# A change to a kernel

A Trainium2 kernel in raw Bass. Each change is traced through the code before it is run; then its result is given, and at the end why.

## The inputs

The reference program's inputs, by name, type and shape:

~~~text
x: float32 [625, 256]
src: int32 [20625]
dst: int32 [20625]
edge_weight: float32 [20625]
L0_gnn_W1: float32 [256, 256]
L0_gnn_b1: float32 [256]
L0_gnn_g1: float32 [256]
L0_gnn_be1: float32 [256]
L0_gnn_W2: float32 [256, 256]
L0_gnn_b2: float32 [256]
L0_gnn_g2: float32 [256]
L0_gnn_be2: float32 [256]
L0_gnn_eps: float32 [1]
L0_mix_Wqkv: float32 [768, 256]
L0_mix_bqkv: float32 [768]
L0_mix_Wproj: float32 [256, 256]
L0_mix_bproj: float32 [256]
L0_mix_temperature: float32 [1, 8, 1, 1]
L0_ffn_gate_w: float32 [256, 8]
L0_ffn_gate_b: float32 [8]
L0_ffn_W1: float32 [8, 256, 512]
L0_ffn_b1: float32 [8, 512]
L0_ffn_W2: float32 [8, 512, 256]
L0_ffn_b2: float32 [8, 256]
~~~

## The kernel

This version passes the check below. Parts that the changes do not touch are left out, as marked.

~~~python
from contextlib import ExitStack
import concourse.bass as bass
from concourse import mybir
F32 = mybir.dt.float32
BF16 = mybir.dt.bfloat16
F16 = mybir.dt.float16
I32 = mybir.dt.int32
ALU = mybir.AluOpType
ACT = mybir.ActivationFunctionType
AX = mybir.AxisListType
RMAX = bass.bass_isa.ReduceOp.max
N = 625
H, D = 8, 32
D1 = D + 1
C = 256
NT, R = 5, 125
KC = C // 128
HALF = 313
NP = 2 * HALF
E = 20625
NX, HID = 8, 512
MC = HID // 128
LN_EPS = 1e-5
GROUP = 7
GROUPS = 3
TILES_REG = GROUP * GROUPS
REGIONS = H
TILES = TILES_REG * REGIONS
REAL_TILES = -(-E // 128)
STEP = 81
WIN = 18
BEFORE = 6
KEYS = WIN * NT
TILE_OFF = [(j * 128 * N) // E for j in range(TILES_REG)]
REG_NODES = TILE_OFF[-1] + WIN
REG_COLS = REG_NODES * NT
AW = STEP * (REGIONS - 1) + REG_NODES
COL = {n: i for i, n in enumerate(["gb1", "gb1_", "gg1", "gg1_", "gbe1", "gbe1_",
                                   "gb2", "gb2_", "gg2", "gg2_", "gbe2", "gbe2_"])}
COL_FB1 = 12
COLS = COL_FB1 + NX * MC
ROW_BQKV, ROW_BPROJ, ROW_GB, ROW_TEMP, ROW_EPS = 0, 768, 1024, 1032, 1040
ROWS = 1041
CST_ID, CST_IOTA, CST_KEY = 0, 128, 256
CST_RANK = CST_KEY + TILES
CST_DST = CST_RANK + NX
CSTS = CST_DST + N
SCALE2 = float(D) ** 0.5
SCALE = float(D) ** 0.25
SHIFT = SCALE2
REST = 2.0 * (float(D) - 0.5 * SCALE2 * SCALE2)
def graph_layer(nc, x, esrc, edst, ew, cst, cols, rows, wqkvT, wprojT, gw1, gw2, gatew, fw1, fw2, fb2, out):
    with ExitStack() as ctx:
        def sb(name, shape, dt=F32):
            return ctx.enter_context(nc.sbuf_tensor(name, shape, dt))
        def sem(name):
            return ctx.enter_context(nc.semaphore(name))
        ps = ctx.enter_context(nc.psum_tensor("ps", [128, 8, 512], F32))
        ps16 = ps[:, :, :].bitcast(F16)
        TS = R + 1
        x_sb = sb("x_sb", [R, NT, C])
        cst_sb = sb("cst_sb", [128, CSTS])
        cols_sb = sb("cols_sb", [128, COLS])
# ... lines 64 to 70 left out
        gw2_sb = sb("gw2_sb", [128, KC, C])
        gatew_sb = sb("gatew_sb", [128, KC, NX])
        fb2_sb = sb("fb2_sb", [NX, C])
        fw1_sb = sb("fw1_sb", [128, 2, KC, HID])
        fw2_sb = sb("fw2_sb", [128, 2, MC, C])
        ident = cst_sb[:, CST_ID:CST_ID + 128]
        iota = cst_sb[:, CST_IOTA:CST_IOTA + 128]
        ident16 = sb("ident16", [128, 128], F16)
# ... lines 79 to 86 left out
        ones = sb("ones", [128, 32])
        rest_c = sb("rest_c", [128, R])
        zeros = sb("zeros", [128, 512], BF16)
# ... lines 90 to 97 left out
        any_p = sb("any_p", [128, 1])
        any_all = sb("any_all", [128, 1])
        flag = sb("flag", [128, 1], I32)
        oh_src = sb("oh_src", [128, GROUPS, GROUP, R])
        oh_key = sb("oh_key", [128, GROUPS, GROUP, KEYS])
        oh_dst = sb("oh_dst", [128, GROUPS, GROUP, KEYS])
        A = sb("A", [R, NT, AW])
        full_dst = oh_key[:, 0:1].rearrange("p g q k -> p (g q k)")
        full_src = sb("full_src", [128, R])
        in_chunk = sb("in_chunk", [128, TILES])
        qk = sb("qk", [R, NT, 2 * C])
        v1 = sb("v1", [R, NT, H, D1])
        ss = sb("ss", [R, NT, 2 * H])
        nrm = sb("nrm", [R, NT, 2 * H])
        qT = sb("qT", [128, H, NP], F16)
        kT = sb("kT", [128, H, NP], F16)
        work = sb("work", [128, 2 * NT * NP])
        sq = work[0:R, 0:NT * 2 * C].rearrange("p (t c) -> p t c", t=NT)
        split = work[0:R, 0:NT * 4 * C].bitcast(F16).rearrange("p (t a h s d) -> p t a h s d", t=NT, a=2, h=H, s=4)
        P = work[0:R, :].rearrange("p (s k n) -> p s k n", s=2, k=NT)
        act_h = work[:, 0:2 * MC * NP].rearrange("p (s m n) -> p s m n", s=2, m=MC)
        temp = sb("temp", [128, 2])
        vrest = sb("vrest", [R, H * D1])
        ysum = sb("ysum", [R, 2, NT, D1])
# ... lines 122 to 134 left out
        acc = sb("acc", [R, NT, C])
        x2n = y
        x2T = xnT
        prob = sb("prob", [R, NT, NX])
        red = sb("red", [R, NT])
        rank1 = sb("rank1", [R, NT, NX])
        top1 = sb("top1", [R, NT, NX])
        rest = sb("rest", [R, NT, NX])
        top2 = sb("top2", [R, NT, NX])
        cw = sb("cw", [R, NT, NX])
        cwe = sb("cwe", [R, NX, NT])
        cwT = sb("cwT", [NX, N])
        cst_in, rows_in, cols_in, edges_in = (sem(n) for n in ("cst_in", "rows_in", "cols_in", "edges_in"))
        x_in = [sem(f"x_in{t}") for t in range(NT)]
        wqkv_in, wsmall_in = sem("wqkv_in"), sem("wsmall_in")
        fw_in = [sem("fw_in0"), sem("fw_in1")]
        out_done = sem("out_done")
        consts_set = sem("consts_set")
        dve_step = sem("dve_step")
        ln_var, ln_std, xn_ready = sem("ln_var"), sem("ln_std"), sem("xn_ready")
# ... lines 155 to 164 left out
        adj_zeroed, adj_ready, chunk_set = sem("adj_zeroed"), sem("adj_ready"), sem("chunk_set")
        scores_ready, squares_ready, pv_done, head_step, y_ready, yT_ps, yT_ready = (
            sem(n) for n in ("scores_ready", "squares_ready", "pv_done", "head_step", "y_ready", "yT_ps", "yT_ready"))
# ... lines 168 to 172 left out
        x2n_ready, x2T_ps, x2T_ready = sem("x2n_ready"), sem("x2T_ps"), sem("x2T_ready")
        gate_ps, logits_ready, exp_ready, cw_ready = sem("gate_ps"), sem("logits_ready"), sem("exp_ready"), sem("cw_ready")
        cwT_ps, cwT_ready, bias_ps = sem("cwT_ps"), sem("cwT_ready"), sem("bias_ps")
        up_ps, gelu_ready, down_ps, down_added = sem("up_ps"), sem("gelu_ready"), sem("down_ps"), sem("down_added")
        MIX = (2, 3, 6, 7, 2)
        block = ctx.enter_context(nc.Block())
        @block.sync
        def _(sp):
            for t in range(NT):
                sp.dma_start(x_sb[:, t, :], x[t * R:(t + 1) * R, :]).then_inc(x_in[t], 16)
            sp.dma_start(src_i[:, :], esrc[:, :]).then_inc(edges_in, 16)
            sp.dma_start(dst_i[:, :], edst[:, :]).then_inc(edges_in, 16)
            sp.dma_start(w_sb[:, :], ew[:, :]).then_inc(edges_in, 16)
            sp.dma_start(wqkv_sb[:, :, :], wqkvT.rearrange("(k p) n -> p k n", p=128)).then_inc(wqkv_in, 16)
            sp.dma_start(cols_sb[:, :], cols[:, :]).then_inc(cols_in, 16)
            for dst, src in ((wproj_sb, wprojT), (gw1_sb, gw1), (gw2_sb, gw2), (gatew_sb, gatew)):
                sp.dma_start(dst[:, :, :], src.rearrange("(k p) n -> p k n", p=128)).then_inc(wsmall_in, 16)
            sp.dma_start(fb2_sb[:, :], fb2[:, :]).then_inc(wsmall_in, 16)
            for s in range(2):
                sp.dma_start(fw1_sb[:, s], fw1[s].rearrange("(k p) n -> p k n", p=128)).then_inc(fw_in[s], 16)
                sp.dma_start(fw2_sb[:, s], fw2[s].rearrange("(k p) n -> p k n", p=128)).then_inc(fw_in[s], 16)
            with sp.Fori(0, NX // 2 - 1) as i:
                for s in range(2):
                    sp.wait_ge(down_ps, (i * 2 + s + 1) * NT)
                    w1 = fw1[bass.ds(i * 2 + 2 + s, 1)].rearrange("e (k p) n -> p (e k) n", p=128)
                    w2 = fw2[bass.ds(i * 2 + 2 + s, 1)].rearrange("e (k p) n -> p (e k) n", p=128)
                    sp.dma_start(fw1_sb[:, s], w1).then_inc(fw_in[s], 16)
                    sp.dma_start(fw2_sb[:, s], w2).then_inc(fw_in[s], 16)
            for t in range(NT):
                sp.wait_ge(down_added, NX * NT + t + 1)
                sp.dma_start(out[t * R:(t + 1) * R, :], acc[:, t, :]).then_inc(out_done, 16)
            sp.wait_ge(out_done, 16 * NT)
        @block.gpsimd
        def _(pool):
            nc.gpsimd.memset(A[:, :, :], 0.0).then_inc(adj_zeroed, 1)
            for t in range(NT):
                pool.wait_ge(lo_ready, t + 1)
                nc.gpsimd.tensor_copy(split[:, t, 0, :, 2, :], split[:, t, 0, :, 1, :])
                nc.gpsimd.tensor_copy(split[:, t, 1, :, 3, :], split[:, t, 1, :, 1, :]).then_inc(split_ready, 1)
            pool.wait_ge(edges_in, 48)
            with pool.Fori(0, H // 2) as i:
                for n in range(2 * GROUPS):
                    g = n % GROUPS
                    pool.wait_ge(key_ready, i * (2 * GROUPS) + (n + 1))
                    pool.wait_ge(group_free, i * (2 * GROUPS) + (n + 1))
                    wt = w_sb[:, bass.ds(i * (2 * TILES_REG) + n * GROUP, GROUP)]
                    nc.gpsimd.tensor_tensor(oh_dst[:, g], oh_key[:, g], wt.unsqueeze(2).to_broadcast([128, GROUP, KEYS]),
                                            ALU.mult).then_inc(dst_ready, 1)
            pool.wait_ge(any_ready, 1)
            nc.gpsimd.partition_all_reduce(any_all[:, :], any_p[:, :], 128, RMAX).then_inc(flag_max, 1)
        @block.scalar
        def _(act):
            act.dma_start(cst_sb[:, :], cst[:, :]).then_inc(cst_in, 16)
            act.dma_start(rows_sb[:, :], rows.partition_broadcast(128)).then_inc(rows_in, 16)
            act.wait_ge(consts_set, 8)
            act.wait_ge(ln_var, 1)
            nc.scalar.activation(std[0:R, :], mv[0:R, :, 1], ACT.Sqrt, bias=eps_c[0:R, :]).then_inc(ln_std, 1)
            for t in range(NT):
                act.wait_ge(xT_ps, t + 1)
                nc.scalar.copy(xnT[:, :, t * R:(t + 1) * R],
                               ps[:, 2 + t % 2, 0:KC * R].rearrange("p (m r) -> p m r", m=KC)).then_inc(xT_ready, 1)
            for t in range(NT):
                act.wait_ge(qkv_ready, t + 1)
                nc.scalar.activation(sq[:, t, :], qk[:, t, :], ACT.Square).then_inc(sq_ready, 1)
            act.wait_ge(ss_ready, 1)
            nc.scalar.activation(nrm[:, :, 0:H], ss[:, :, 0:H], ACT.Sqrt, scale=SCALE2).then_inc(nrm_ready, 1)
            nc.scalar.activation(nrm[:, :, H:2 * H], ss[:, :, H:2 * H], ACT.Sqrt).then_inc(nrm_ready, 1)
            for t in range(NT):
                act.wait_ge(qk_normed, t + 1)
                for a in range(2):
                    nc.scalar.copy(split[:, t, a, :, 0::3 - a, :][:, :, 0:2],
                                   qk[:, t, a * C:(a + 1) * C].rearrange("p (h d) -> p h d", d=D)
                                   .unsqueeze(2).to_broadcast([R, H, 2, D])).then_inc(hi_ready, 1)
            for t in range(NT):
                act.wait_ge(qkT_ps, t + 1)
                for a, buf in ((0, qT), (1, kT)):
                    bank = ps16[:, 2 * (t % 2) + a, 0:H * TS].rearrange("p (h r) -> p h r", h=H)
                    nc.scalar.copy(buf[:, :, t * R:(t + 1) * R], bank[:, :, 0:R]).then_inc(qkT_ready, 1)
            act.wait_ge(rows_in, 16)
            with act.Fori(0, H // 2) as i:
                for s in range(2):
                    nc.scalar.copy(temp[0:R, s:s + 1],
                                   rows_sb[0:R, bass.ds(i * 2 + (ROW_TEMP + s), 1)]).then_inc(temp_ready, 1)
                    act.wait_ge(temp_ready, i * 2 + (s + 1))
                    act.wait_ge(pv_done, i * 2 + (s + 1))
# ... lines 258 to 263 left out
            def y_out():
                for t in range(NT):
                    act.wait_ge(yT_ps, t + 1)
                    nc.scalar.copy(yT[:, :, t * R:(t + 1) * R],
                                   ps[:, 2 + t % 2, 0:KC * R].rearrange("p (m r) -> p m r", m=KC)).then_inc(yT_ready, 1)
            def linear_out(layer):
                for m in range(KC):
                    act.wait_ge(lin_ps, layer * KC + m + 1)
                    if layer == 1 and m == 0:
                        act.wait_ge(bn_ready, 1)
                    b = cols_sb[:, (COL["gb1"] if layer == 0 else COL["gb2"]) + m:][:, 0:1]
                    nc.scalar.activation(hT[:, m, :].rearrange("p (a n) -> p a n", a=2), ps[:, 4 * m:4 * m + 2, 0:HALF],
                                         ACT.Identity, bias=b).then_inc(lin_ready, 1)
            def bn_std(layer):
                act.wait_ge(bvar_ready, layer + 1)
                nc.scalar.activation(bstd[:, :], bmv[:, :, 1], ACT.Sqrt, bias=eps_c[:, :]).then_inc(bstd_ready, 1)
            act.wait_ge(cols_in, 16)
            y_out()
            linear_out(0)
            bn_std(0)
            linear_out(1)
            bn_std(1)
            act.wait_ge(ln_var, 2)
            nc.scalar.activation(std[0:R, :], mv[0:R, :, 1], ACT.Sqrt, bias=eps_c[0:R, :]).then_inc(ln_std, 1)
            for t in range(NT):
                act.wait_ge(x2T_ps, t + 1)
                nc.scalar.copy(x2T[:, :, t * R:(t + 1) * R],
                               ps[:, t % 2, 0:KC * R].rearrange("p (m r) -> p m r", m=KC)).then_inc(x2T_ready, 1)
            act.wait_ge(logits_ready, 1)
            nc.scalar.activation(prob[:, :, :], prob[:, :, :], ACT.Exp).then_inc(exp_ready, 1)
            with act.Fori(0, NX // 2) as i:
                for s in range(2):
                    for m in range(MC):
                        g = s * MC + m
                        act.wait_ge(up_ps, i * (2 * MC) + g + 1)
                        b = cols_sb[:, bass.ds(i * (2 * MC) + (COL_FB1 + g), 1)]
                        nc.scalar.activation(act_h[:, s, m, :].rearrange("p (a n) -> p a n", a=2),
                                             ps[:, 2 * (m % 2):2 * (m % 2) + 2, 0:HALF],
                                             ACT.Gelu, bias=b).then_inc(gelu_ready, 1)
        @block.vector
        def _(dve):
            steps = [0]
            def then(ins):
                steps[0] += 1
                ins.then_inc(dve_step, 1)
                dve.wait_ge(dve_step, steps[0])
            nc.vector.memset(eps_c[:, :], LN_EPS).then_inc(consts_set, 1)
            nc.vector.memset(zeros[:, :], 0.0).then_inc(consts_set, 1)
            nc.vector.memset(shift_c[:, :], SHIFT).then_inc(consts_set, 1)
            nc.vector.memset(ones[:, :], 1.0).then_inc(consts_set, 1)
            nc.vector.memset(rest_c[:, :], REST).then_inc(consts_set, 1)
            for buf in (xnT, qT):
                nc.vector.memset(buf[:, :, N:NP], 0.0).then_inc(consts_set, 1)
            nc.vector.memset(v1[:, :, :, D:D1].rearrange("p t h o -> p t (h o)"), 1.0).then_inc(consts_set, 1)
            dve.wait_ge(consts_set, 8)
            def row_norm(src, dst, ready, layer):
                for t in range(NT):
# ... lines 321 to 329 left out
                for t in range(NT):
                    nc.vector.tensor_scalar(dst[:, t, :], src[:, t, :], mv[0:R, t, 0:1], rstd[0:R, t:t + 1],
                                            ALU.subtract, ALU.mult).then_inc(ready, 1)
            row_norm(x_sb, xn, xn_ready, 0)
            dve.wait_ge(edges_in, 48)
            dve.wait_ge(cst_in, 16)
            nc.vector.tensor_copy(ident16[:, :], ident)
            nc.vector.tensor_copy(srcf[:, :], src_i[:, :])
            then(nc.vector.tensor_copy(dstf[:, :], dst_i[:, :]))
            then(nc.vector.tensor_scalar(chunk[:, :], srcf[:, :], float(R), None, ALU.is_ge))
            for c in range(2, NT):
# ... lines 341 to 348 left out
            nc.vector.tensor_tensor(w_out[:, :], out_win[:, :], w_sb[:, :], ALU.mult)
            nc.vector.reduce_max(any_p[:, :], out_win[:, 0:REAL_TILES], AX.X).then_inc(any_ready, 1)
            dve.wait_ge(rows_in, 16)
            for t in range(NT):
# ... lines 353 to 355 left out
                nc.vector.tensor_tensor(v1[:, t, :, 0:D],
                                        ps[0:R, 5 + 2 * (t % 2), 0:256].rearrange("p (h d) -> p h d", d=D),
                                        rows_sb[0:R, ROW_BQKV + 512:ROW_BQKV + 768].rearrange("p (h d) -> p h d", d=D),
                                        ALU.add).then_inc(qkv_ready, 1)
            for t in range(NT):
                dve.wait_ge(sq_ready, t + 1)
# ... lines 362 to 380 left out
            def add_region(i, r):
                dve.wait_ge(region_ps, i * 2 + (r + 1))
                dve.wait_ge(region_added, i * 2 + (r + 2))
                span = A[:, :, bass.ds(i * (2 * STEP) + r * STEP, REG_NODES)]
                nc.vector.tensor_tensor(span, span, ps[0:R, r, 0:REG_COLS].rearrange("p (d c) -> p c d", c=NT),
                                        ALU.add).then_inc(region_added, 1)
# ... lines 387 to 445 left out
            def aggregate():
                for m in range(KC):
                    dve.wait_ge(agg_ps, m + 1)
                    nc.vector.scalar_tensor_tensor(gT[:, m, :].rearrange("p (a n) -> p a n", a=2),
                                                   xnT[:, m, :].rearrange("p (a n) -> p a n", a=2), eps1[:, :],
                                                   ps[:, 4 * m:4 * m + 2, 0:HALF], ALU.mult, ALU.add).then_inc(agg_ready, 1)
# ... lines 452 to 476 left out
            for t in range(NT):
                dve.wait_ge(mix_ps, t + 1)
                nc.vector.tensor_tensor(acc[:, t, :], acc[:, t, :], ps[0:R, MIX[t], 0:C],
                                        ALU.add).then_inc(mix_added, 1)
            dve.wait_ge(mix_added, NT)
            row_norm(acc, x2n, x2n_ready, 1)
# ... lines 483 to 486 left out
            def per_row(op_out, a, b, op):
                then(nc.vector.tensor_tensor(op_out, a, b[:, :].unsqueeze(2).to_broadcast([R, NT, NX]), op))
# ... lines 489 to 496 left out
            def first_max(src, dst):
                then(nc.vector.tensor_reduce(red[:, :], src[:, :, :], AX.X, ALU.max))
                per_row(rank1[:, :, :], src[:, :, :], red, ALU.is_equal)
                then(nc.vector.tensor_tensor(rank1[:, :, :], rank1[:, :, :], rank, ALU.mult))
                then(nc.vector.tensor_reduce(red[:, :], rank1[:, :, :], AX.X, ALU.max))
                per_row(dst[:, :, :], rank1[:, :, :], red, ALU.is_equal)
            first_max(prob, top1)
            then(nc.vector.scalar_tensor_tensor(rest[:, :, :], top1[:, :, :], -2.0, prob[:, :, :], ALU.mult, ALU.add))
            first_max(rest, top2)
            then(nc.vector.tensor_tensor(top1[:, :, :], top1[:, :, :], top2[:, :, :], ALU.add))
            then(nc.vector.tensor_tensor(cw[:, :, :], top1[:, :, :], prob[:, :, :], ALU.mult))
            nc.vector.tensor_copy(cwe[:, :, :], cw[:, :, :].rearrange("p t e -> p e t")).then_inc(cw_ready, 1)
            dve.wait_ge(cwT_ps, 1)
            nc.vector.tensor_copy(cwT[:, 0:4 * R], ps[0:NX, 7, 0:4 * R])
            nc.vector.tensor_copy(cwT[:, 4 * R:N], ps[0:NX, 6, 0:R]).then_inc(cwT_ready, 1)
            for t in range(NT):
                dve.wait_ge(bias_ps, t + 1)
                nc.vector.tensor_tensor(acc[:, t, :], acc[:, t, :],
                                        ps[0:R, 4 + t % 4, 0:C], ALU.add).then_inc(down_added, 1)
            with dve.Fori(0, NX // 2) as i:
                for s in range(2):
                    for t in range(NT):
                        dve.wait_ge(down_ps, i * (2 * NT) + (s * NT + t + 1))
                        wcol = cwe[:, :, :].rearrange("p e t -> p (e t)")[:, bass.ds(i * (2 * NT) + (s * NT + t), 1)]
                        nc.vector.scalar_tensor_tensor(acc[:, t, :], ps[0:R, 4 + t % 4, 0:C],
                                                       wcol, acc[:, t, :], ALU.mult, ALU.add).then_inc(down_added, 1)
        @block.tensor
        def _(pe):
            pe.sem_inc(group_free, GROUPS)
            pe.sem_inc(region_added, 2)
            pe.sem_inc(squares_ready, 2)
            pe.sem_inc(pv_done, 2)
            pe.sem_inc(gelu_ready, 2)
            pe.wait_ge(cst_in, 16)
            pe.wait_ge(consts_set, 8)
            for t in range(NT):
                pe.wait_ge(xn_ready, t + 1)
# ... lines 534 to 567 left out
            def scores(i, s, kt):
                u = s * NT + kt
                pe.wait_ge(squares_ready, i * (2 * NT) + (u + 1))
                head = i * 2 + s
                for a in range(2):
                    last = nc.tensor.matmul(ps[0:R, 2 + 2 * (u % 2) + a, 0:HALF],
                                            kT_flat[:, bass.ds(head * NP + kt * R, R)],
                                            qT_flat[:, bass.ds(head * NP + a * HALF, HALF)], start=True, stop=True)
                last.then_inc(scores_ready, 1)
# ... lines 577 to 585 left out
            def weigh(i, s):
                pe.wait_ge(squares_ready, i * (2 * NT) + ((s + 1) * NT + 2))
                for qt in range(NT):
                    for kt in range(NT):
                        last = nc.tensor.matmul(ps[0:R, 6 + s, qt * D1:(qt + 1) * D1], P[:, s, kt, qt * R:(qt + 1) * R],
                                                v1_flat[:, bass.ds(kt * (H * D1) + (i * 2 + s) * D1, D1)],
                                                start=(kt == 0), stop=(kt == NT - 1))
                last.then_inc(pv_done, 1)
# ... lines 594 to 652 left out
            def mix_attention(t):
                for k in range(KC):
                    nc.tensor.matmul(ps[0:R, MIX[t], 0:C], yT[:, k, t * R:(t + 1) * R], wproj_sb[:, k, :],
                                     start=(k == 0), stop=False, skip_group_check=True)
            def mix_gin(t):
                for m in range(KC):
                    last = nc.tensor.matmul(ps[0:R, MIX[t], m * 128:(m + 1) * 128], gT[:, m, t * R:(t + 1) * R], ident,
                                            start=False, stop=(m == KC - 1), skip_group_check=True)
                last.then_inc(mix_ps, 1)
# ... lines 662 to 687 left out
            for t in range(NT):
                pe.wait_ge(x2n_ready, t + 1)
                if t >= 2:
                    pe.wait_ge(x2T_ready, t - 1)
# ... lines 692 to 698 left out
                    last = nc.tensor.matmul(ps[0:R, 7, t * NX:(t + 1) * NX], x2T[:, k, t * R:(t + 1) * R],
                                            gatew_sb[:, k, :], start=(k == 0), stop=(k == KC - 1))
            last.then_inc(gate_ps, 1)
            pe.wait_ge(cw_ready, 1)
            for t in range(NT):
                o = ps[0:NX, 7, t * R:(t + 1) * R] if t < 4 else ps[0:NX, 6, 0:R]
                last = nc.tensor.transpose(o, cw[:, t, :], ident[0:R, 0:R])
            last.then_inc(cwT_ps, 1)
            pe.wait_ge(cwT_ready, 1)
            for t in range(NT):
                if t == 4:
                    pe.wait_ge(down_added, 1)
                nc.tensor.matmul(ps[0:R, 4 + t % 4, 0:C], cwT[:, t * R:(t + 1) * R],
                                 fb2_sb[:, :], start=True, stop=True).then_inc(bias_ps, 1)
            with pe.Fori(0, NX // 2) as i:
                for s in range(2):
                    pe.wait_ge(fw_in[s], i * 32 + 32)
                    for m in range(MC):
                        g = s * MC + m
                        pe.wait_ge(gelu_ready, i * (2 * MC) + (g + 1))
                        for k in range(KC):
                            for a in range(2):
                                last = nc.tensor.matmul(ps[:, 2 * (m % 2) + a, 0:HALF],
                                                        fw1_sb[:, s, k, m * 128:(m + 1) * 128],
                                                        x2T[:, k, a * HALF:(a + 1) * HALF],
                                                        start=(k == 0), stop=(k == KC - 1))
                        last.then_inc(up_ps, 1)
                    pe.wait_ge(gelu_ready, i * (2 * MC) + ((s + 1) * MC + 2))
                    for t in range(NT):
                        if t == 0 or t == 4:
                            pe.wait_ge(down_added, i * (2 * NT) + (s * NT + NT + t // 4))
                        for k in range(MC):
                            last = nc.tensor.matmul(ps[0:R, 4 + t % 4, 0:C],
                                                    act_h[:, s, k, t * R:(t + 1) * R], fw2_sb[:, s, k, :],
                                                    start=(k == 0), stop=(k == MC - 1))
                        last.then_inc(down_ps, 1)
def kernel(**inputs):
    import numpy as np
    import concourse.bacc as bacc
    from concourse.bass_utils import run_bass_kernel_spmd
    a = {k: np.asarray(v) for k, v in inputs.items()}
    f32 = np.float32
    def edge_tiles(v, fill):
        pad = np.full(TILES * 128, fill, v.dtype)
        pad[:E] = v
        return np.ascontiguousarray(pad.reshape(TILES, 128).T)
    cst = np.zeros((128, CSTS), f32)
    cst[:, CST_ID:CST_ID + 128] = np.eye(128, dtype=f32)
    cst[:, CST_IOTA:CST_IOTA + 128] = np.arange(128, dtype=f32)
    first = [STEP * (t // TILES_REG) + TILE_OFF[t % TILES_REG] for t in range(TILES)]
    cst[:, CST_KEY:CST_KEY + TILES] = np.array([NT * (BEFORE - f) for f in first], f32)
    cst[:, CST_RANK:CST_RANK + NX] = np.arange(NX, 0, -1, dtype=f32)
    cst[:, CST_DST:CST_DST + N] = np.arange(N, dtype=f32)
    def by_partition(v):
        return v.reshape(-1, 128).T
    cols = np.concatenate([by_partition(a["L0_gnn_" + k]) for k in ("b1", "g1", "be1", "b2", "g2", "be2")]
                          + [by_partition(a["L0_ffn_b1"].reshape(-1))], axis=1)
    rows = np.concatenate([a["L0_mix_bqkv"], a["L0_mix_bproj"], a["L0_ffn_gate_b"],
                           a["L0_mix_temperature"].reshape(-1), a["L0_gnn_eps"]])
    arrays = {
        "x": a["x"], "esrc": edge_tiles(a["src"], 0), "edst": edge_tiles(a["dst"], N - 1),
        "ew": edge_tiles(a["edge_weight"], 0), "cst": cst, "cols": cols, "rows": rows,
        "wqkvT": a["L0_mix_Wqkv"].T, "wprojT": a["L0_mix_Wproj"].T, "gw1": a["L0_gnn_W1"], "gw2": a["L0_gnn_W2"],
        "gatew": a["L0_ffn_gate_w"], "fw1": a["L0_ffn_W1"], "fw2": a["L0_ffn_W2"], "fb2": a["L0_ffn_b2"],
    }
    arrays = {k + "_dram": np.ascontiguousarray(v) for k, v in arrays.items()}
    nc = bacc.Bacc("TRN2", target_bir_lowering=False, num_devices=1)
    args = [nc.dram_tensor(k, v.shape, mybir.dt.from_np(v.dtype), kind="ExternalInput").ap() for k, v in arrays.items()]
    out = nc.dram_tensor("out_dram", (N, C), F32, kind="ExternalOutput").ap()
    graph_layer(nc, *args, out)
    r = run_bass_kernel_spmd(nc, [arrays], core_ids=[0])
    return r.results[0]["out_dram"]
~~~

## The check

Each version is built for the chip and then run in the instruction-level simulator with its race detector on. The run must end, and the outputs must be finite and agree with the reference within bounds. A version can fail by a data race, a semaphore race, a deadlock, NaN or inf, wrong values, a read of memory that it has not written, or a refusal by the build. The simulator fills memory that was never written with NaN and refuses most reads of bytes that still belong to an earlier tile. The race detector takes semaphore waits and drains, with what follows from them, as order. Queue order serves between TensorE's matmuls and transposes, except in the row-tile case below; on another engine it does not order a compute instruction's write after an earlier compute instruction's read, whatever the distance. It also counts as data races, when nothing orders them, two engines on one PSUM bank and 32-partition quadrant, reads included; two matmuls from different row tiles of one tiling mode into one bank and quadrant; and two Pool instructions in which different Q7 cores both read or both write the same 16 partitions, the cores being counted from each operand's start partition. A wait on an engine's compute instruction covers its earlier compute instructions. Most reads of SBUF or PSUM bytes last written under another tensor's name are refused, padding included.

## Change 1, to the kernel above

~~~diff
--- before.py
+++ after.py
@@ -20,6 +20,10 @@
 E = 20625
 NX, HID = 8, 512
 MC = HID // 128
+XTILES = (2 * N - NX) // 128 + NX
+XTILES_MIN = -(-2 * N // 128)
+SCRATCH = XTILES + 2
+EXPERT = KC * HID + MC * C
 LN_EPS = 1e-5
 GROUP = 7
 GROUPS = 3
@@ -44,7 +48,11 @@
 CST_ID, CST_IOTA, CST_KEY = 0, 128, 256
 CST_RANK = CST_KEY + TILES
 CST_DST = CST_RANK + NX
-CSTS = CST_DST + N
+CST_TRI = CST_DST + N
+CST_THR = CST_TRI + 128
+CST_LT = CST_THR + NT
+CST_G = CST_LT + NX * NX
+CSTS = CST_G + XTILES
 SCALE2 = float(D) ** 0.5
 SCALE = float(D) ** 0.25
 SHIFT = SCALE2
@@ -71,8 +79,9 @@
         gw2_sb = sb("gw2_sb", [128, KC, C])
         gatew_sb = sb("gatew_sb", [128, KC, NX])
         fb2_sb = sb("fb2_sb", [NX, C])
-        fw1_sb = sb("fw1_sb", [128, 2, KC, HID])
-        fw2_sb = sb("fw2_sb", [128, 2, MC, C])
+        arena = sb("arena", [128, max(NX * EXPERT, 2 * EXPERT + 2 * NT * NP + TILES_REG * (R + 2 * KEYS))])
+        W_WORK = 2 * EXPERT
+        W_OH = W_WORK + 2 * NT * NP
         ident = cst_sb[:, CST_ID:CST_ID + 128]
         iota = cst_sb[:, CST_IOTA:CST_IOTA + 128]
         ident16 = sb("ident16", [128, 128], F16)
@@ -98,9 +107,10 @@
         any_p = sb("any_p", [128, 1])
         any_all = sb("any_all", [128, 1])
         flag = sb("flag", [128, 1], I32)
-        oh_src = sb("oh_src", [128, GROUPS, GROUP, R])
-        oh_key = sb("oh_key", [128, GROUPS, GROUP, KEYS])
-        oh_dst = sb("oh_dst", [128, GROUPS, GROUP, KEYS])
+        ohs = arena[:, W_OH:W_OH + TILES_REG * (R + 2 * KEYS)]
+        oh_src = ohs[:, 0:TILES_REG * R].rearrange("p (g q r) -> p g q r", g=GROUPS, q=GROUP)
+        oh_key = ohs[:, TILES_REG * R:TILES_REG * (R + KEYS)].rearrange("p (g q k) -> p g q k", g=GROUPS, q=GROUP)
+        oh_dst = ohs[:, TILES_REG * (R + KEYS):].rearrange("p (g q k) -> p g q k", g=GROUPS, q=GROUP)
         A = sb("A", [R, NT, AW])
         full_dst = oh_key[:, 0:1].rearrange("p g q k -> p (g q k)")
         full_src = sb("full_src", [128, R])
@@ -111,11 +121,10 @@
         nrm = sb("nrm", [R, NT, 2 * H])
         qT = sb("qT", [128, H, NP], F16)
         kT = sb("kT", [128, H, NP], F16)
-        work = sb("work", [128, 2 * NT * NP])
+        work = arena[:, W_WORK:W_OH]
         sq = work[0:R, 0:NT * 2 * C].rearrange("p (t c) -> p t c", t=NT)
         split = work[0:R, 0:NT * 4 * C].bitcast(F16).rearrange("p (t a h s d) -> p t a h s d", t=NT, a=2, h=H, s=4)
         P = work[0:R, :].rearrange("p (s k n) -> p s k n", s=2, k=NT)
-        act_h = work[:, 0:2 * MC * NP].rearrange("p (s m n) -> p s m n", s=2, m=MC)
         temp = sb("temp", [128, 2])
         vrest = sb("vrest", [R, H * D1])
         ysum = sb("ysum", [R, 2, NT, D1])
@@ -138,17 +147,41 @@
         prob = sb("prob", [R, NT, NX])
         red = sb("red", [R, NT])
         rank1 = sb("rank1", [R, NT, NX])
-        top1 = sb("top1", [R, NT, NX])
+        tops = sb("tops", [R, 2, NT, NX])
+        top1, top2 = tops[:, 0], tops[:, 1]
         rest = sb("rest", [R, NT, NX])
-        top2 = sb("top2", [R, NT, NX])
         cw = sb("cw", [R, NT, NX])
-        cwe = sb("cwe", [R, NX, NT])
+        pair = sb("pair", [R, 2, NT, NX])
+        wtop = sb("wtop", [R, 2, NT])
+        sel = sb("sel", [R, NT, NX], BF16)
+        tri = sb("tri", [128, 128], BF16)
+        ones16 = sb("ones16", [128, 128], BF16)
+        tiles_gt = sb("tiles_gt", [R, NX, NT])
+        tiles_e = sb("tiles_e", [R, NX])
+        before = sb("before", [R, NX, NX])
+        base_e = sb("base_e", [R, NX])
+        slot_e = sb("slot_e", [R, NT, NX])
+        slot_f = sb("slot_f", [R, 2, NT])
+        slot_i = sb("slot_i", [R, 2, NT], I32)
+        end_e = sb("end_e", [R, NX])
+        past = sb("past", [R, XTILES, NX])
+        meta = sb("meta", [R, XTILES + 1])
+        meta_i = sb("meta_i", [R, XTILES + 1], I32)
+        x_rows = sb("x_rows", [128, C])
+        xT_t = sb("xT_t", [128, KC, 128])
+        h_rows = sb("h_rows", [128, HID])
+        hT_t = sb("hT_t", [128, MC, 128])
+        y_rows = sb("y_rows", [128, C])
+        got = qk[:, :, :].rearrange("p t (j c) -> p t j c", j=2)
         cwT = sb("cwT", [NX, N])
         cst_in, rows_in, cols_in, edges_in = (sem(n) for n in ("cst_in", "rows_in", "cols_in", "edges_in"))
         x_in = [sem(f"x_in{t}") for t in range(NT)]
         wqkv_in, wsmall_in = sem("wqkv_in"), sem("wsmall_in")
-        fw_in = [sem("fw_in0"), sem("fw_in1")]
-        out_done = sem("out_done")
+        fw_in = sem("fw_in")
+        scratch_zeroed, scattered, tile_in, y_written, out_done = (
+            sem(n) for n in ("scratch_zeroed", "scattered", "tile_in", "y_written", "out_done"))
+        all_written = sem("all_written")
+        gathered = [sem(f"gathered{t}") for t in range(NT)]
         consts_set = sem("consts_set")
         dve_step = sem("dve_step")
         ln_var, ln_std, xn_ready = sem("ln_var"), sem("ln_std"), sem("xn_ready")
@@ -173,7 +206,13 @@
         x2n_ready, x2T_ps, x2T_ready = sem("x2n_ready"), sem("x2T_ps"), sem("x2T_ready")
         gate_ps, logits_ready, exp_ready, cw_ready = sem("gate_ps"), sem("logits_ready"), sem("exp_ready"), sem("cw_ready")
         cwT_ps, cwT_ready, bias_ps = sem("cwT_ps"), sem("cwT_ready"), sem("bias_ps")
-        up_ps, gelu_ready, down_ps, down_added = sem("up_ps"), sem("gelu_ready"), sem("down_ps"), sem("down_added")
+        sel_ready, rank_ps, slots_ready, meta_ready, bias_added = (
+            sem(n) for n in ("sel_ready", "rank_ps", "slots_ready", "meta_ready", "bias_added"))
+        x_turned, xT_copied, up_ps, up_copied, h_turned, gelu_ready, down_ps, y_copied, tile_added = (
+            sem(n) for n in ("x_turned", "xT_copied", "up_ps", "up_copied", "h_turned", "gelu_ready", "down_ps",
+                             "y_copied", "tile_added"))
+        x_slots = nc.dram_tensor("x_slots", (SCRATCH * 128, C), F32, kind="Internal").ap()
+        y_slots = nc.dram_tensor("y_slots", (XTILES * 128, C), F32, kind="Internal").ap()
         MIX = (2, 3, 6, 7, 2)
         block = ctx.enter_context(nc.Block())
         @block.sync
@@ -188,18 +227,37 @@
             for dst, src in ((wproj_sb, wprojT), (gw1_sb, gw1), (gw2_sb, gw2), (gatew_sb, gatew)):
                 sp.dma_start(dst[:, :, :], src.rearrange("(k p) n -> p k n", p=128)).then_inc(wsmall_in, 16)
             sp.dma_start(fb2_sb[:, :], fb2[:, :]).then_inc(wsmall_in, 16)
-            for s in range(2):
-                sp.dma_start(fw1_sb[:, s], fw1[s].rearrange("(k p) n -> p k n", p=128)).then_inc(fw_in[s], 16)
-                sp.dma_start(fw2_sb[:, s], fw2[s].rearrange("(k p) n -> p k n", p=128)).then_inc(fw_in[s], 16)
-            with sp.Fori(0, NX // 2 - 1) as i:
-                for s in range(2):
-                    sp.wait_ge(down_ps, (i * 2 + s + 1) * NT)
-                    w1 = fw1[bass.ds(i * 2 + 2 + s, 1)].rearrange("e (k p) n -> p (e k) n", p=128)
-                    w2 = fw2[bass.ds(i * 2 + 2 + s, 1)].rearrange("e (k p) n -> p (e k) n", p=128)
-                    sp.dma_start(fw1_sb[:, s], w1).then_inc(fw_in[s], 16)
-                    sp.dma_start(fw2_sb[:, s], w2).then_inc(fw_in[s], 16)
-            for t in range(NT):
-                sp.wait_ge(down_added, NX * NT + t + 1)
+            def expert(e):
+                sp.dma_start(arena[:, e * EXPERT:e * EXPERT + KC * HID].rearrange("p (k n) -> p k n", k=KC),
+                             fw1[e].rearrange("(k p) n -> p k n", p=128)).then_inc(fw_in, 16)
+                sp.dma_start(arena[:, e * EXPERT + KC * HID:(e + 1) * EXPERT].rearrange("p (k n) -> p k n", k=MC),
+                             fw2[e].rearrange("(k p) n -> p k n", p=128)).then_inc(fw_in, 16)
+            expert(0)
+            expert(1)
+            sp.wait_ge(adj_ready, 1)
+            sp.wait_ge(pv_done, H + 2)
+            for e in range(2, NX):
+                expert(e)
+            sp.wait_ge(scattered, 16 * 2 * NT)
+            sp.wait_ge(meta_ready, 1)
+            n_tiles = sp.value_load(meta_i[0:1, XTILES:XTILES + 1], min_val=XTILES_MIN, max_val=XTILES)
+            def load(g, before_it):
+                if before_it is not None:
+                    sp.wait_ge(x_turned, before_it)
+                sp.dma_start(x_rows[:, :], x_slots[bass.ds(g * 128, 128), :]).then_inc(tile_in, 16)
+            def store(g):
+                sp.wait_ge(y_copied, g + 1)
+                sp.dma_start(y_slots[bass.ds(g * 128, 128), :], y_rows[:, :]).then_inc(y_written, 16)
+            load(0, None)
+            load(1, 1)
+            with sp.Fori(0, n_tiles - 1) as g:
+                load(g + 2, g + 2)
+                store(g)
+            store(n_tiles - 1)
+            sp.wait_ge(y_written, n_tiles * 16 + 16)
+            sp.sem_inc(all_written, 1)
+            for t in range(NT):
+                sp.wait_ge(tile_added, t + 1)
                 sp.dma_start(out[t * R:(t + 1) * R, :], acc[:, t, :]).then_inc(out_done, 16)
             sp.wait_ge(out_done, 16 * NT)
         @block.gpsimd
@@ -220,10 +278,27 @@
                                             ALU.mult).then_inc(dst_ready, 1)
             pool.wait_ge(any_ready, 1)
             nc.gpsimd.partition_all_reduce(any_all[:, :], any_p[:, :], 128, RMAX).then_inc(flag_max, 1)
+            pool.wait_ge(slots_ready, 1)
+            pool.wait_ge(x2n_ready, NT)
+            pool.wait_ge(scratch_zeroed, 16)
+            for t in range(NT):
+                for j in range(2):
+                    nc.gpsimd.indirect_dma_start(
+                        out=x_slots[:, :], out_offset=bass.IndirectOffsetOnAxis(ap=slot_i[:, j, t:t + 1], axis=0),
+                        in_=x2n[:, t, :], in_offset=None).then_inc(scattered, 16)
+            pool.wait_ge(all_written, 1)
+            for t in range(NT):
+                for j in range(2):
+                    nc.gpsimd.indirect_dma_start(
+                        out=got[:, t, j, :], out_offset=None, in_=y_slots[:, :],
+                        in_offset=bass.IndirectOffsetOnAxis(ap=slot_i[:, j, t:t + 1], axis=0)).then_inc(gathered[t], 16)
         @block.scalar
         def _(act):
             act.dma_start(cst_sb[:, :], cst[:, :]).then_inc(cst_in, 16)
             act.dma_start(rows_sb[:, :], rows.partition_broadcast(128)).then_inc(rows_in, 16)
+            act.wait_ge(consts_set, 8)
+            act.dma_start(x_slots.rearrange("(g p) c -> p g c", p=128),
+                          zeros[:, :].bitcast(F32).unsqueeze(1).to_broadcast([128, SCRATCH, C])).then_inc(scratch_zeroed, 16)
             act.wait_ge(consts_set, 8)
             act.wait_ge(ln_var, 1)
             nc.scalar.activation(std[0:R, :], mv[0:R, :, 1], ACT.Sqrt, bias=eps_c[0:R, :]).then_inc(ln_std, 1)
@@ -291,15 +366,24 @@
                                ps[:, t % 2, 0:KC * R].rearrange("p (m r) -> p m r", m=KC)).then_inc(x2T_ready, 1)
             act.wait_ge(logits_ready, 1)
             nc.scalar.activation(prob[:, :, :], prob[:, :, :], ACT.Exp).then_inc(exp_ready, 1)
-            with act.Fori(0, NX // 2) as i:
-                for s in range(2):
-                    for m in range(MC):
-                        g = s * MC + m
-                        act.wait_ge(up_ps, i * (2 * MC) + g + 1)
-                        b = cols_sb[:, bass.ds(i * (2 * MC) + (COL_FB1 + g), 1)]
-                        nc.scalar.activation(act_h[:, s, m, :].rearrange("p (a n) -> p a n", a=2),
-                                             ps[:, 2 * (m % 2):2 * (m % 2) + 2, 0:HALF],
-                                             ACT.Gelu, bias=b).then_inc(gelu_ready, 1)
+            act.wait_ge(meta_ready, 1)
+            n_tiles = act.value_load(meta_i[0:1, XTILES:XTILES + 1], min_val=XTILES_MIN, max_val=XTILES)
+            def copy_xT(g):
+                act.wait_ge(x_turned, g + 1)
+                nc.scalar.copy(xT_t[:, :, :], ps[:, 2, 0:KC * 128].rearrange("p (m r) -> p m r", m=KC)).then_inc(xT_copied, 1)
+            def gelu(g):
+                e = act.value_load(meta_i[0:1, bass.ds(g, 1)], min_val=0, max_val=NX - 1)
+                act.wait_ge(h_turned, g + 1)
+                for m in range(MC):
+                    b = cols_sb[:, bass.ds(e * MC + (COL_FB1 + m), 1)]
+                    nc.scalar.activation(hT_t[:, m, :], ps[:, 1, m * 128:(m + 1) * 128], ACT.Gelu,
+                                         bias=b).then_inc(gelu_ready, 1)
+            copy_xT(0)
+            copy_xT(1)
+            with act.Fori(0, n_tiles - 1) as g:
+                gelu(g)
+                copy_xT(g + 2)
+            gelu(n_tiles - 1)
         @block.vector
         def _(dve):
             steps = [0]
@@ -334,6 +418,8 @@
             dve.wait_ge(edges_in, 48)
             dve.wait_ge(cst_in, 16)
             nc.vector.tensor_copy(ident16[:, :], ident)
+            nc.vector.tensor_copy(tri[:, :], cst_sb[:, CST_TRI:CST_TRI + 128])
+            nc.vector.memset(ones16[:, :], 1.0)
             nc.vector.tensor_copy(srcf[:, :], src_i[:, :])
             then(nc.vector.tensor_copy(dstf[:, :], dst_i[:, :]))
             then(nc.vector.tensor_scalar(chunk[:, :], srcf[:, :], float(R), None, ALU.is_ge))
@@ -503,30 +589,77 @@
             first_max(prob, top1)
             then(nc.vector.scalar_tensor_tensor(rest[:, :, :], top1[:, :, :], -2.0, prob[:, :, :], ALU.mult, ALU.add))
             first_max(rest, top2)
-            then(nc.vector.tensor_tensor(top1[:, :, :], top1[:, :, :], top2[:, :, :], ALU.add))
-            then(nc.vector.tensor_tensor(cw[:, :, :], top1[:, :, :], prob[:, :, :], ALU.mult))
-            nc.vector.tensor_copy(cwe[:, :, :], cw[:, :, :].rearrange("p t e -> p e t")).then_inc(cw_ready, 1)
+            nc.vector.tensor_tensor(sel[:, :, :], top1, top2, ALU.add).then_inc(sel_ready, 1)
+            then(nc.vector.tensor_tensor(pair[:, :, :, :].rearrange("p j t e -> p j (t e)"),
+                                         tops[:, :, :, :].rearrange("p j t e -> p j (t e)"),
+                                         prob[:, :, :].rearrange("p t e -> p (t e)").unsqueeze(1)
+                                         .to_broadcast([R, 2, NT * NX]), ALU.mult))
+            nc.vector.tensor_tensor(cw[:, :, :], pair[:, 0], pair[:, 1], ALU.add).then_inc(cw_ready, 1)
+            then(nc.vector.tensor_reduce(wtop[:, :, :], pair[:, :, :, :], AX.X, ALU.add))
+            dve.wait_ge(rank_ps, 1)
+            then(nc.vector.tensor_tensor(tiles_gt[:, :, :],
+                                         ps[0:R, 5, NT * NX:(NT + 1) * NX].unsqueeze(2).to_broadcast([R, NX, NT]),
+                                         cst_sb[0:R, CST_THR:CST_THR + NT].unsqueeze(1).to_broadcast([R, NX, NT]),
+                                         ALU.is_gt))
+            then(nc.vector.tensor_reduce(tiles_e[:, :], tiles_gt[:, :, :], AX.X, ALU.add))
+            then(nc.vector.tensor_tensor(before[:, :, :], tiles_e[:, :].unsqueeze(1).to_broadcast([R, NX, NX]),
+                                         cst_sb[0:R, CST_LT:CST_LT + NX * NX].rearrange("p (a b) -> p a b", a=NX),
+                                         ALU.mult))
+            then(nc.vector.tensor_reduce(base_e[:, :], before[:, :, :], AX.X, ALU.add))
+            then(nc.vector.scalar_tensor_tensor(slot_e[:, :, :], base_e[:, :].unsqueeze(1).to_broadcast([R, NT, NX]),
+                                                128.0, ps[0:R, 5, 0:NT * NX].rearrange("p (t e) -> p t e", t=NT),
+                                                ALU.mult, ALU.add))
+            then(nc.vector.tensor_tensor(pair[:, :, :, :].rearrange("p j t e -> p j (t e)"),
+                                         tops[:, :, :, :].rearrange("p j t e -> p j (t e)"),
+                                         slot_e[:, :, :].rearrange("p t e -> p (t e)").unsqueeze(1)
+                                         .to_broadcast([R, 2, NT * NX]), ALU.mult))
+            then(nc.vector.tensor_reduce(slot_f[:, :, :], pair[:, :, :, :], AX.X, ALU.add))
+            nc.vector.tensor_copy(slot_i[:, :, :], slot_f[:, :, :]).then_inc(slots_ready, 1)
+            then(nc.vector.tensor_tensor(end_e[:, :], base_e[:, :], tiles_e[:, :], ALU.add))
+            then(nc.vector.tensor_tensor(past[:, :, :],
+                                         cst_sb[0:R, CST_G:CST_G + XTILES].unsqueeze(2).to_broadcast([R, XTILES, NX]),
+                                         end_e[:, :].unsqueeze(1).to_broadcast([R, XTILES, NX]), ALU.is_ge))
+            nc.vector.tensor_reduce(meta[:, 0:XTILES], past[:, :, :], AX.X, ALU.add)
+            then(nc.vector.tensor_copy(meta[:, XTILES:XTILES + 1], end_e[:, NX - 1:NX]))
+            nc.vector.tensor_copy(meta_i[:, :], meta[:, :]).then_inc(meta_ready, 1)
             dve.wait_ge(cwT_ps, 1)
             nc.vector.tensor_copy(cwT[:, 0:4 * R], ps[0:NX, 7, 0:4 * R])
             nc.vector.tensor_copy(cwT[:, 4 * R:N], ps[0:NX, 6, 0:R]).then_inc(cwT_ready, 1)
             for t in range(NT):
                 dve.wait_ge(bias_ps, t + 1)
-                nc.vector.tensor_tensor(acc[:, t, :], acc[:, t, :],
-                                        ps[0:R, 4 + t % 4, 0:C], ALU.add).then_inc(down_added, 1)
-            with dve.Fori(0, NX // 2) as i:
-                for s in range(2):
-                    for t in range(NT):
-                        dve.wait_ge(down_ps, i * (2 * NT) + (s * NT + t + 1))
-                        wcol = cwe[:, :, :].rearrange("p e t -> p (e t)")[:, bass.ds(i * (2 * NT) + (s * NT + t), 1)]
-                        nc.vector.scalar_tensor_tensor(acc[:, t, :], ps[0:R, 4 + t % 4, 0:C],
-                                                       wcol, acc[:, t, :], ALU.mult, ALU.add).then_inc(down_added, 1)
+                nc.vector.tensor_tensor(acc[:, t, :], acc[:, t, :], ps[0:R, 4 + t % 4, 0:C],
+                                        ALU.add).then_inc(bias_added, 1)
+            dve.wait_ge(meta_ready, 1)
+            n_tiles = dve.value_load(meta_i[0:1, XTILES:XTILES + 1], min_val=XTILES_MIN, max_val=XTILES)
+            def copy_up(g):
+                dve.wait_ge(up_ps, g + 1)
+                nc.vector.tensor_copy(h_rows[:, :], ps[:, 0, 0:HID]).then_inc(up_copied, 1)
+            def copy_y(g):
+                dve.wait_ge(down_ps, g + 1)
+                dve.wait_ge(y_written, g * 16 + 16)
+                nc.vector.tensor_copy(y_rows[:, :], ps[:, 3, 0:C]).then_inc(y_copied, 1)
+            copy_up(0)
+            copy_up(1)
+            copy_y(0)
+            with dve.Fori(1, n_tiles - 1) as g:
+                copy_up(g + 1)
+                copy_y(g)
+            copy_y(n_tiles - 1)
+            for t in range(NT):
+                dve.wait_ge(gathered[t], 32)
+                if t == 0:
+                    dve.wait_ge(bias_added, NT)
+                then(nc.vector.scalar_tensor_tensor(acc[:, t, :], got[:, t, 0, :], wtop[:, 0, t:t + 1], acc[:, t, :],
+                                                    ALU.mult, ALU.add))
+                nc.vector.scalar_tensor_tensor(acc[:, t, :], got[:, t, 1, :], wtop[:, 1, t:t + 1], acc[:, t, :],
+                                               ALU.mult, ALU.add).then_inc(tile_added, 1)
         @block.tensor
         def _(pe):
             pe.sem_inc(group_free, GROUPS)
             pe.sem_inc(region_added, 2)
             pe.sem_inc(squares_ready, 2)
             pe.sem_inc(pv_done, 2)
-            pe.sem_inc(gelu_ready, 2)
+            pe.sem_inc(y_written, 16)
             pe.wait_ge(cst_in, 16)
             pe.wait_ge(consts_set, 8)
             for t in range(NT):
@@ -699,6 +832,14 @@
                     last = nc.tensor.matmul(ps[0:R, 7, t * NX:(t + 1) * NX], x2T[:, k, t * R:(t + 1) * R],
                                             gatew_sb[:, k, :], start=(k == 0), stop=(k == KC - 1))
             last.then_inc(gate_ps, 1)
+            pe.wait_ge(sel_ready, 1)
+            nc.tensor.matmul(ps[0:R, 5, 0:NT * NX], tri[0:R, 0:R], sel[:, :, :].rearrange("p t e -> p (t e)"),
+                             start=True, stop=False, skip_group_check=True)
+            for t in range(NT):
+                last = nc.tensor.matmul(ps[0:R, 5, (t + 1) * NX:(NT + 1) * NX].rearrange("p (t e) -> p t e", e=NX),
+                                        ones16[0:R, 0:R], sel[:, t:t + 1, :].to_broadcast([R, NT - t, NX]),
+                                        start=False, stop=(t == NT - 1), skip_group_check=True)
+            last.then_inc(rank_ps, 1)
             pe.wait_ge(cw_ready, 1)
             for t in range(NT):
                 o = ps[0:NX, 7, t * R:(t + 1) * R] if t < 4 else ps[0:NX, 6, 0:R]
@@ -707,31 +848,48 @@
             pe.wait_ge(cwT_ready, 1)
             for t in range(NT):
                 if t == 4:
-                    pe.wait_ge(down_added, 1)
+                    pe.wait_ge(bias_added, 1)
                 nc.tensor.matmul(ps[0:R, 4 + t % 4, 0:C], cwT[:, t * R:(t + 1) * R],
                                  fb2_sb[:, :], start=True, stop=True).then_inc(bias_ps, 1)
-            with pe.Fori(0, NX // 2) as i:
-                for s in range(2):
-                    pe.wait_ge(fw_in[s], i * 32 + 32)
-                    for m in range(MC):
-                        g = s * MC + m
-                        pe.wait_ge(gelu_ready, i * (2 * MC) + (g + 1))
-                        for k in range(KC):
-                            for a in range(2):
-                                last = nc.tensor.matmul(ps[:, 2 * (m % 2) + a, 0:HALF],
-                                                        fw1_sb[:, s, k, m * 128:(m + 1) * 128],
-                                                        x2T[:, k, a * HALF:(a + 1) * HALF],
-                                                        start=(k == 0), stop=(k == KC - 1))
-                        last.then_inc(up_ps, 1)
-                    pe.wait_ge(gelu_ready, i * (2 * MC) + ((s + 1) * MC + 2))
-                    for t in range(NT):
-                        if t == 0 or t == 4:
-                            pe.wait_ge(down_added, i * (2 * NT) + (s * NT + NT + t // 4))
-                        for k in range(MC):
-                            last = nc.tensor.matmul(ps[0:R, 4 + t % 4, 0:C],
-                                                    act_h[:, s, k, t * R:(t + 1) * R], fw2_sb[:, s, k, :],
-                                                    start=(k == 0), stop=(k == MC - 1))
-                        last.then_inc(down_ps, 1)
+            pe.wait_ge(meta_ready, 1)
+            n_tiles = pe.value_load(meta_i[0:1, XTILES:XTILES + 1], min_val=XTILES_MIN, max_val=XTILES)
+            pe.wait_ge(fw_in, 32 * NX)
+            def expert_of(g):
+                return pe.value_load(meta_i[0:1, bass.ds(g, 1)], min_val=0, max_val=NX - 1)
+            def turn_x(g):
+                pe.wait_ge(tile_in, g * 16 + 16)
+                for k in range(KC):
+                    last = nc.tensor.transpose(ps[:, 2, k * 128:(k + 1) * 128], x_rows[:, k * 128:(k + 1) * 128], ident)
+                last.then_inc(x_turned, 1)
+            def up(g, e):
+                pe.wait_ge(xT_copied, g + 1)
+                for k in range(KC):
+                    last = nc.tensor.matmul(ps[:, 0, 0:HID], xT_t[:, k, :],
+                                            arena[:, bass.ds(e * EXPERT + k * HID, HID)],
+                                            start=(k == 0), stop=(k == KC - 1))
+                last.then_inc(up_ps, 1)
+            def turn_h(g):
+                pe.wait_ge(up_copied, g + 1)
+                for m in range(MC):
+                    last = nc.tensor.transpose(ps[:, 1, m * 128:(m + 1) * 128], h_rows[:, m * 128:(m + 1) * 128], ident)
+                last.then_inc(h_turned, 1)
+            def down(g, e):
+                pe.wait_ge(gelu_ready, (g + 1) * MC)
+                for m in range(MC):
+                    last = nc.tensor.matmul(ps[:, 3, 0:C], hT_t[:, m, :],
+                                            arena[:, bass.ds(e * EXPERT + (KC * HID + m * C), C)],
+                                            start=(m == 0), stop=(m == MC - 1))
+                last.then_inc(down_ps, 1)
+            turn_x(0)
+            up(0, expert_of(0))
+            turn_x(1)
+            with pe.Fori(0, n_tiles - 1) as g:
+                turn_h(g)
+                up(g + 1, expert_of(g + 1))
+                turn_x(g + 2)
+                down(g, expert_of(g))
+            turn_h(n_tiles - 1)
+            down(n_tiles - 1, expert_of(n_tiles - 1))
 def kernel(**inputs):
     import numpy as np
     import concourse.bacc as bacc
@@ -749,6 +907,10 @@
     cst[:, CST_KEY:CST_KEY + TILES] = np.array([NT * (BEFORE - f) for f in first], f32)
     cst[:, CST_RANK:CST_RANK + NX] = np.arange(NX, 0, -1, dtype=f32)
     cst[:, CST_DST:CST_DST + N] = np.arange(N, dtype=f32)
+    cst[:, CST_TRI:CST_TRI + 128] = np.triu(np.ones((128, 128), f32), 1)
+    cst[:, CST_THR:CST_THR + NT] = 128 * np.arange(NT, dtype=f32)
+    cst[:, CST_LT:CST_LT + NX * NX] = np.tril(np.ones((NX, NX), f32), -1).reshape(-1)
+    cst[:, CST_G:CST_G + XTILES] = np.arange(XTILES, dtype=f32)
     def by_partition(v):
         return v.reshape(-1, 128).T
     cols = np.concatenate([by_partition(a["L0_gnn_" + k]) for k in ("b1", "g1", "be1", "b2", "g2", "be2")]
~~~

### Trace

1. Hunks in order.
 - Constants: XTILES = 1242//128 + 8 = 17, XTILES_MIN = 10, SCRATCH = 19, EXPERT = 2·512 + 4·256 = 2048. Four new column ranges in `cst`.
 - `fw1_sb`, `fw2_sb`, `work` and the one-hots become views of `arena`. `act_h` goes.
 - `top1`/`top2` become views of `tops`; routing tensors, `x_rows`, `xT_t`, `h_rows`, `hT_t`, `y_rows` are new; `got` is a view of `qk`.
 - Semaphores: `fw_in` becomes one; scatter, gather, tile and `y_written` semaphores are added. DRAM `x_slots` and `y_slots` are added.
 - SP: eight expert loads, then tile loads and stores. Pool: scatter and gather. ACT: zero fill, `copy_xT`, `gelu`. DVE: routing, `copy_up`, `copy_y`, final combine.
 - PE: rank matmuls into bank 5, tile pipeline on banks 0 to 3. Host: fills the new constants.

2. Space. The second `max` term is 4096 + 6260 + 21·(125 + 180) = 16761 floats, the first 16384. The removed tensors were 8192 + 8192 + 25040 + 25620 = 67044 bytes, exactly 16761 floats. The other growth is about 10 KiB; the full total cannot be formed from the printed lines, so it is left there.

3. Do expert loads 2 to 7 overwrite live arena bytes? They cover floats 4096 to 16383, so `work` and most of the one-hots. SP waits `sp.wait_ge(pv_done, H + 2)`: PE adds 2 and each of eight heads adds 1, so 10 means every `weigh` has finished reading P. `sp.wait_ge(adj_ready, 1)` guards the one-hots; the line that signals it is left out. Experts 0 and 1 lie in floats 0 to 4095, which no other view uses. All views share the name `arena`.

4. Rank matmuls in bank 5. The first has `start=True` on columns 0:40, which clears the bits of the whole bank over the quadrants written. The following ones have `start=False` on columns (t+1)·8 to 48. Does column block 40:48 start from stale data? The Trainium skill's PSUM page says a matmul without the first flag overwrites where the bit is clear, so t=0 overwrites columns 40:48 and later t add. `triu(…, 1)` gives the strict prefix; block 5 holds the counts on every partition.

5. Routing arithmetic. `is_gt` against 0, 128, 256, 384, 512 gives ceil(count/128). `tril(-1)` sums earlier experts, so `base_e` is the first tile. `slot_e` = 128·base + rank, at most 2175, exact in fp32. `past` counts experts that ended at or before g, which is the expert of tile g for g < n_tiles. For g = n_tiles it would be 8, yet `expert_of` is called at most with n_tiles − 1.
 The second write of `pair` follows reads by `cw` and `wtop`; the `then` on `wtop` waits for both. `meta`'s two writers are covered by the `then` on the second.

6. Bias matmuls reuse bank 5 at t=1. `pe.wait_ge(cwT_ready, 1)` follows, on DVE, both reads of bank 5 and the copies from banks 7 and 6, so that reuse is ordered.

7. Scratch DRAM. ACT's zero fill waits `consts_set` 8, and Pool waits `scratch_zeroed` 16 before scattering. SP waits `scattered` 160, the full sum of ten DMAs. `load(g + 2)` reaches tile n_tiles ≤ 17 of 19. Slots are unique, since each node picks two different experts. Gathers wait `all_written`, raised after `y_written` reaches 16·n + 16, and fetch only rows below 128·n.

8. `y_written` starts with PE's 16. `copy_y(0)` waits 16, `copy_y(1)` waits 32, which needs store 0. Could a store supply the 16 that trip 0 waits for? Store 0 waits `y_copied` 1, raised only after that wait; each later threshold needs every increment so far.

9. Deadlock, first trips. `load(0)`; `turn_x(0)` on `tile_in` 16; `load(1)` on `x_turned` 1; `copy_xT(0)`; `up(0)`; `turn_x(1)`; `load(2)` on `x_turned` 2. In PE trip 0: `turn_h(0)` on `up_copied` 1, `up(1)` on `xT_copied` 2, `turn_x(2)` on `tile_in` 48, `down(0)` on `gelu_ready` 4. DVE does `copy_up(1)` then `copy_y(0)`; SP stores 0. Nothing waits in a circle, and the last counts match: n+1 turns, n ups, n downs.

10. Reuse of banks 0, 1, 2 and the SBUF buffers.
 - Bank 2: `turn_x(g+2)` follows `up(g+1)`, which waited `xT_copied` g+2.
 - `xT_t`: `copy_xT(g+2)` waits `x_turned` g+3, behind `up(g+1)` on PE.
 - Bank 0: `up(g+1)` follows `turn_h(g)`, which waited `up_copied` g+1.
 - `h_rows`: `copy_up(g+1)` waits `up_ps` g+2, behind `turn_h(g)`.
 - Bank 1 and `hT_t`: `down(g)` waits `gelu_ready` 4(g+1), and `gelu(g+1)` waits for `turn_h(g+1)` behind `down(g)`.

11. Bank 3: must `down(g+1)` wait for DVE's `copy_y(g)`, which reads `ps[:, 3, 0:C]`? PE has no wait on `y_copied`. Middle trip, g=4: `down(5)` is in PE trip 5 behind `turn_x(7)`, which waits `tile_in` for load 7. SP issues load 7 after `store(4)`, and that waited `sp.wait_ge(y_copied, g + 1)` = 5. So inside the loop the order is carried through SP's program order.

12. The last trip, with n_tiles = 12. The final PE loop trip is g=10: `turn_h(10)`, `up(11)`, `turn_x(12)`, `down(10)`. Then, outside the loop, come `turn_h(11)` and `down(11, …)`, with no further `turn_x`.
 The last tile load is number 12, issued in SP trip 10, after `store(9)`. It therefore proves only `copy_y(9)`. `turn_h(11)` waits `up_copied` 12, raised by `copy_up(11)`. DVE's trip 10 is `copy_up(g + 1)` first and `copy_y(g)` second, so that increment precedes `copy_y(10)`. `down(11)` waits `gelu_ready` 48, raised by ACT, which waits only on `h_turned` 12 and its own earlier work.

13. Does any other path put `copy_y(10)` before `down(11)`? `store(10)` waits for it, but PE observes nothing that SP does after that store, neither `store(11)` nor what follows it. `fw_in` is waited for once, before the tiles. So DVE's read of bank 3 for tile 10 and PE's write of bank 3 for tile 11 are unordered. Moreover `copy_y(10)` also waits `y_written` 176, the completion of store 9, so it can be late. The same holds for any n_tiles from 10 to 17. The Trainium skill's PSUM page says such a TensorE write beside a VectorE read of one bank and quadrant is not arbitrated.

14. Final combine. `gathered[t]` waits 32 for both gathers, `bias_added` 5 covers the earlier writes of `acc`, and `then` orders the two updates. SP stores on `tile_added`.

15. Weighing. Routing, scratch traffic and the counts hold in the printed lines; the unseen `adj_ready` line and the space total remain residual doubts. The bank 3 hole at the tail exists on every schedule as a missing order: `down(n_tiles - 1, …)` against `copy_y(n_tiles - 2)`. The forecast is a data race in PSUM.

Verdict before the run: it fails with a data race (chance of passing: 7 in 100).

### Result

The version failed with a data race.

~~~text
PsumBankConflict: PSUM bank conflict (core 0): PE WRITE(ps) and the earlier DVE READ(ps) both use PSUM bank 3, partitions 0-31, and nothing orders them: the earlier instruction is DVE instruction #272 and engine PE is only synchronized with DVE instructions through #271.
Prior Instruction I-1273 : DVE TensorCopy wait:S[y_written]>=R[DVE_tmp_1270] out=[dt.float32@y_rows_set:[[256, 128], [1, 256]]] in=[dt.float32@ps_set+1536:[[4096, 128], [1, 256]]]  update:S[y_copied]++1
Current Instruction I-2184 :  PE Matmult out=[dt.float32@ps_set+1536:[[4096, 128], [1, 256]]] in=[dt.float32@arena_set:R[PE_tmp_2182][[16761, 128], [1, 256]], dt.float32@hT_t_set:[[512, 128], [1, 128]]] start_tensor_calc=True stop_tensor_calc=False tile_size=(128, 128) tile_position=(0, 0) 
~~~

## Trying a fix

Steps 12 and 13 found it. DVE's I-1273, instruction #272, is the `copy_y` read of bank 3; PE's I-2184 is the first matmul of the tail `down`, synchronized only through #271. Only that tail call lacks an order, so it needs `y_copied` to reach `n_tiles - 1`.

~~~diff
--- before.py
+++ after.py
@@ -890,4 +890,5 @@
                 down(g, expert_of(g))
             turn_h(n_tiles - 1)
+            pe.wait_ge(y_copied, n_tiles - 1)
             down(n_tiles - 1, expert_of(n_tiles - 1))
 def kernel(**inputs):
~~~

The count `n_tiles - 1` is reached by `copy_y(n_tiles - 2)`, whose inputs are the loop's last `down` and the store before it. Neither needs the tail `down`, so no circle forms. The next increment of `y_copied` follows that `down`, so the count is clean. No space is added. The remaining risk is a fault in the gathers or the final combine, which run after the reported matmul. Chance of passing: 86 in 100.

The patched version ran through, but was refused by a rule of the check.

~~~text
negative_wait: it waits on a semaphore against a negative constant, or a register that may be negative, for which a chip waits for ever: leave such a wait out: ['PE_tmp_2158']
~~~

### A second try, on top of the first

The run shows that the first cause was right: the bank 3 conflict is gone and the version ran through. The patch fell short in form. The message names one register, `PE_tmp_2158`, and no line. By elimination it is likely the one behind the added `pe.wait_ge(y_copied, n_tiles - 1)`: it is PE's only printed wait whose count comes out below `n_tiles`, with a net subtraction. Its value is at least 9, but the rule evidently does not see that. The repair needs the same order from a count without a subtraction. `y_written` holds PE's 16 plus 16 per store, so `n_tiles * 16` means that stores 0 to `n_tiles - 2` landed. `store(n_tiles - 2)` waited for `copy_y(n_tiles - 2)`, so the read of bank 3 is over. Seeding `y_copied` would also serve, but touches more lines.

~~~diff
--- before.py
+++ after.py
@@ -890,5 +890,5 @@
                 down(g, expert_of(g))
             turn_h(n_tiles - 1)
-            pe.wait_ge(y_copied, n_tiles - 1)
+            pe.wait_ge(y_written, n_tiles * 16)
             down(n_tiles - 1, expert_of(n_tiles - 1))
 def kernel(**inputs):
~~~

`store(n_tiles - 2)` is in SP's last loop trip and needs nothing from the tail `down`, so the wait ends. The last store comes after the tail `down`, through `copy_y(n_tiles - 1)`, so its uncounted increment follows the wait. DVE waits for the same count already. The earlier run ended otherwise clean; what remains is doubt about which register the rule named. Chance of passing: 91 in 100.

The patched version passed the check.

The pass confirms that the tail `down` was the open call and that the refused register came from the first try's added wait. The patched version was not run on a chip. It cures the fault but adds more order than needed: only the end of `copy_y(n_tiles - 2)` is required, and PE now waits for that tile's store to land as well. The check reported no other fault in the patched version.

## Why change 1 failed

The deciding rule, that two engines on one PSUM bank and quadrant must be ordered, comes from the check's message and from the Trainium skill's PSUM page. That page says the chip does not arbitrate: an overlap raises an error and spoils the read. An earlier `down` would also overwrite the unread tile. Harm depends on timing, since `copy_y` also waits for a store.

Before the change PE waited for the reader itself: `pe.wait_ge(down_added, i * (2 * NT) + (s * NT + NT + t // 4))` stood ahead of the `down` matmuls that reused their output banks, then banks 4 to 7, in each trip.

The first try's run adds a second rule, from its message: a wait's register must not be one that may be negative, since a chip waits for ever on a negative count. The check refused the register of `n_tiles - 1` although `min_val=XTILES_MIN` keeps it at 9 or more.

The trace in hindsight. The forecast was right, and by the right cause. Step 11 found the order SP carries inside the loop; steps 12 and 13 decided it, with counts that recount correctly for 12 tiles: load 12 after `store(9)`, `up_copied` 12, `gelu_ready` 48, `y_written` 176.

Step 2's total and step 3's `adj_ready` signal rested on left-out lines; the patched version, with both unchanged, settles them for the check. Step 7's gather range was closed by arithmetic. The patched version leaves `y_slots` unfilled beyond the stored tiles and passed, so the check accepts these gathers.

To carry over. When a software-pipelined loop's last trip is peeled and drops a stage, check again each buffer reuse that was ordered only through that stage, here a PSUM bank ordered through the next tile's load.
